# A change to a kernel

A Trainium2 kernel in Tile for eight cores. Each change is traced through the code before it is run; then its result is given, and at the end why.

## The reference

~~~python
import numpy as np
import jax
import jax.numpy as jnp
def _softmax(x, axis=-1):
    return jax.nn.softmax(x, axis=axis)
def _gelu(x):
    return jax.nn.gelu(x, approximate=True)
def _silu(x):
    return jax.nn.silu(x)
def _sigmoid(x):
    return jax.nn.sigmoid(x)
def _layernorm(x, axis=-1, eps=1e-05):
    m = jnp.mean(x, axis=axis, keepdims=True)
    v = jnp.var(x, axis=axis, keepdims=True)
    return (x - m) / jnp.sqrt(v + eps)
def _scatter_add(tgt, idx, src, axis=0):
    return tgt.at[idx].add(src)
def _segment_sum(src, seg, n):
    return jax.ops.segment_sum(src, seg, n)
kernel_name = 'mk_flamingo_gated_d1_seqx_r4_c52141'
def setup_float32(seed: int=0):
    np.random.seed(seed)
    _w = jnp.asarray
    def _rec_inputs():
        import jax
        import jax.numpy as jnp
        _rk = jax.random.key(0)
        x = 7.22e-05 + 1 * jax.random.normal(jax.random.fold_in(_rk, 1), (8, 256, 512), jnp.float32)
        _lenS = 256 - jax.random.randint(jax.random.fold_in(_rk, 7), (8,), 0, max(1, 256 // 4) + 1, jnp.int32)
        _lenS2 = 256 - jax.random.randint(jax.random.fold_in(_rk, 8), (8,), 0, max(1, 256 // 4) + 1, jnp.int32)
        _ctx_512P = jax.random.normal(jax.random.fold_in(_rk, 11), (8, 16, 128), jnp.float32)
        _ctx_512c = jax.random.dirichlet(jax.random.fold_in(_rk, 511), 0.3 * jnp.ones((16,), jnp.float32), (8, 256))
        _ctx_512t = jnp.einsum('bsk,bkd->bsd', _ctx_512c, _ctx_512P)
        _ctx_512t = _ctx_512t * jax.lax.rsqrt(jnp.mean(jnp.square(_ctx_512t)) + 1e-12) * 0.953939
        ctx_512 = -0.000514642 + 1.00011 * (_ctx_512t + 0.3 * jax.random.normal(jax.random.fold_in(_rk, 611), (8, 256, 128), jnp.float32))
        _g = jax.random.normal(jax.random.fold_in(_rk, 9001), (2, 1), jnp.float32)
        _g = jnp.sign(_g) * jnp.maximum(jnp.abs(_g), 1.0) + (_g == 0) * 1.0
        g_xattn = _g[0]
        g_ffn = _g[1]
        return (x, ctx_512, g_xattn, g_ffn)
    x, ctx_512, g_xattn, g_ffn = _rec_inputs()
    def _L0_xattn_setup():
        import jax, jax.numpy as jnp
        import numpy as np
        import math
        NUM_Q_HEADS = 32
        NUM_KV_HEADS = 8
        key = jax.random.key(0)
        k1, k2, k3 = jax.random.split(key, 3)
        B, S, E = (2, 512, 512)
        kv_E = NUM_KV_HEADS * (E // NUM_Q_HEADS)
        q = jax.random.normal(k1, (B, S, E), dtype=jnp.float32)
        k = jax.random.normal(k2, (B, S, kv_E), dtype=jnp.float32)
        v = jax.random.normal(k3, (B, S, kv_E), dtype=jnp.float32)
        return {'q': q, 'k': k, 'v': v}
    _L0_xattn_all = _L0_xattn_setup()
    _L0_xattn_in = {k: v for k, v in _L0_xattn_all.items() if k in ()}
    del _L0_xattn_all
    def _L0_ffn_setup():
        import jax, jax.numpy as jnp
        import numpy as np
        HIDDEN = 512
        INTER = 1408
        B, S = (2, 512)
        def _ternary(key, shape):
            return jax.random.randint(key, shape, -1, 2).astype(jnp.float32)
        key = jax.random.key(0)
        ks = jax.random.split(key, 7)
        x = jax.random.normal(ks[0], (B, S, HIDDEN), dtype=jnp.float32)
        gate_w = _ternary(ks[1], (INTER, HIDDEN))
        up_w = _ternary(ks[2], (INTER, HIDDEN))
        down_w = _ternary(ks[3], (HIDDEN, INTER))
        gate_s = jax.random.uniform(ks[4], (INTER,), minval=0.01, maxval=0.1, dtype=jnp.float32)
        up_s = jax.random.uniform(ks[5], (INTER,), minval=0.01, maxval=0.1, dtype=jnp.float32)
        down_s = jax.random.uniform(ks[6], (HIDDEN,), minval=0.01, maxval=0.1, dtype=jnp.float32)
        return {'x': x, 'gate_w': gate_w, 'up_w': up_w, 'down_w': down_w, 'gate_s': gate_s, 'up_s': up_s, 'down_s': down_s}
    _L0_ffn_all = _L0_ffn_setup()
    _L0_ffn_in = {k: v for k, v in _L0_ffn_all.items() if k in ('gate_w', 'up_w', 'down_w', 'gate_s', 'up_s', 'down_s')}
    del _L0_ffn_all
    return {'x': x, 'ctx_512': ctx_512, 'g_xattn': g_xattn, 'g_ffn': g_ffn, 'L0_ffn_gate_w': _L0_ffn_in['gate_w'], 'L0_ffn_up_w': _L0_ffn_in['up_w'], 'L0_ffn_down_w': _L0_ffn_in['down_w'], 'L0_ffn_gate_s': _L0_ffn_in['gate_s'], 'L0_ffn_up_s': _L0_ffn_in['up_s'], 'L0_ffn_down_s': _L0_ffn_in['down_s']}
def reference_float32(x, ctx_512, g_xattn, g_ffn, L0_ffn_gate_w, L0_ffn_up_w, L0_ffn_down_w, L0_ffn_gate_s, L0_ffn_up_s, L0_ffn_down_s):
    import jax
    import jax.numpy as jnp
    def _L0_xattn_ref(q, k, v):
        import jax, jax.numpy as jnp
        import numpy as np
        import math
        NUM_Q_HEADS = 32
        NUM_KV_HEADS = 8
        B, S, E = q.shape
        H, KV = (NUM_Q_HEADS, NUM_KV_HEADS)
        D = E // H
        G = H // KV
        scale = math.sqrt(D)
        qh = q.reshape(B, S, KV, G, D).transpose(0, 2, 3, 1, 4)
        kh = k.reshape(B, S, KV, D).transpose(0, 2, 1, 3)
        vh = v.reshape(B, S, KV, D).transpose(0, 2, 1, 3)
        scores = jnp.einsum('bkgsd,bktd->bkgst', qh, kh) / scale
        weights = jax.nn.softmax(scores, axis=-1)
        out = jnp.einsum('bkgst,bktd->bkgsd', weights, vh)
        return out.transpose(0, 3, 1, 2, 4).reshape(B, S, E)
    def _L0_ffn_ref(x, gate_w, up_w, down_w, gate_s, up_s, down_s):
        import jax, jax.numpy as jnp
        import numpy as np
        HIDDEN = 512
        INTER = 1408
        B, S = (2, 512)
        def _ternary(key, shape):
            return jax.random.randint(key, shape, -1, 2).astype(jnp.float32)
        b, s, h = x.shape
        xf = x.reshape(b * s, h)
        g = jnp.einsum('th,ih->ti', xf, gate_w) * gate_s
        u = jnp.einsum('th,ih->ti', xf, up_w) * up_s
        hdn = jax.nn.silu(g) * u
        out = jnp.einsum('ti,hi->th', hdn, down_w) * down_s
        return out.reshape(b, s, -1)
    x = x + jnp.tanh(g_xattn[0]) * _L0_xattn_ref(_layernorm(x, axis=-1), ctx_512, ctx_512)
    x = x + jnp.tanh(g_ffn[0]) * _L0_ffn_ref(_layernorm(x, axis=-1), L0_ffn_gate_w, L0_ffn_up_w, L0_ffn_down_w, L0_ffn_gate_s, L0_ffn_up_s, L0_ffn_down_s)
    return x
_drawn_inputs = setup_float32
def setup_float32(seed=0):
    import zlib
    import numpy as np
    out = dict(_drawn_inputs(seed))
    spreads = {}
    factors = {}
    for name, (base, spread) in spreads.items():
        noise = np.random.default_rng([zlib.crc32(name.encode()), seed]).standard_normal(out[name].shape)
        drawn = base * np.exp(spread * noise) if base else spread * noise
        out[name] = jnp.asarray(drawn.astype(out[name].dtype))
    for name, factor in factors.items():
        out[name] = (out[name] * factor).astype(out[name].dtype)
    return out
def setup_inputs():
    return {k: jnp.asarray(v).astype(jnp.bfloat16) for k, v in setup_float32(0).items()}
def reference(**inputs):
    out = reference_float32(**{k: v.astype(jnp.float32) for k, v in inputs.items()})
    return jax.tree.map(lambda v: v.astype(jnp.bfloat16), out)
~~~

## The kernel

This version passes the check below.

~~~python
import concourse.bass as bass
from concourse import mybir
from concourse.libnrt import (
    PhysicalAddress,
    get_dma_mask_from_physical,
    logical_to_physical_core_id,
)
F32 = mybir.dt.float32
BF16 = mybir.dt.bfloat16
ALU = mybir.AluOpType
AF = mybir.ActivationFunctionType
ENG = mybir.EngineType
BRANCH = (ENG.PE, ENG.Activation, ENG.DVE, ENG.Pool, ENG.SP)
N_CORES = 8
GROUPS = [list(range(N_CORES))]
EPS = 1e-5
NT = 11
K_NORM2 = 170.0
def input_shard_spec():
    cores = ("core_a", "core_b", "hbm")
    return {
        "x": (cores, None, None),
        "ctx_512": (cores, None, None),
    }
def kernel(tc, ins, outs):
    nc = tc.nc
    x, ctx = ins["x"], ins["ctx_512"]
    gw, uw, dw = ins["L0_ffn_gate_w"], ins["L0_ffn_up_w"], ins["L0_ffn_down_w"]
    gs, us, ds = ins["L0_ffn_gate_s"], ins["L0_ffn_up_s"], ins["L0_ffn_down_s"]
    out = outs[0]
    with (
        tc.tile_pool(name="one", bufs=1) as one,
        tc.tile_pool(name="work", bufs=2) as work,
        tc.tile_pool(name="small", bufs=4) as small,
        tc.tile_pool(name="pp", bufs=3) as pp,
        tc.tile_pool(name="psc", bufs=2, space=bass.MemoryType.PSUM) as psc,
        tc.tile_pool(name="pgu", bufs=2, space=bass.MemoryType.PSUM) as pgu,
        tc.tile_pool(name="pm", bufs=2, space=bass.MemoryType.PSUM) as pm,
    ):
        x_sb = one.tile([128, 2, 512], BF16, name="x_sb")
        ctx_sb = one.tile([128, 2, 8, 16], BF16, name="ctx_sb")
        s_rows = one.tile([2 * NT, 128], BF16, name="s_rows")
        s_col = one.tile([128, 2 * NT], F32, name="s_col")
        h_col = one.tile([128, NT], F32, name="h_col")
        c_col = one.tile([128, NT], F32, name="c_col")
        ds_row = one.tile([128, 512], BF16, name="ds_row")
        ds_tg = one.tile([128, 512], BF16, name="ds_tg")
        g_t = one.tile([128, 4, NT * 128], BF16, name="g_t")
        u_t = one.tile([128, 4, NT * 128], BF16, name="u_t")
        d_t = one.tile([128, NT, 512], BF16, name="d_t")
        d_s = one.tile([128, NT, 512], BF16, name="d_s")
        g_in = one.tile([128, 2], BF16, name="g_in")
        tg_x = one.tile([128, 1], F32, name="tg_x")
        sq = one.tile([128, 16, 16], F32, name="sq")
        norm2 = one.tile([128, 16], F32, name="norm2")
        too_long = one.tile([128, 16], BF16, name="too_long")
        flag = one.tile([1, 1], mybir.dt.int32, name="flag")
        tg = one.tile([128, 2], F32, name="tg")
        ones = one.tile([128, 128], BF16, name="ones")
        ident = one.tile([128, 128], BF16, name="ident")
        neg_half = one.tile([128, 1], F32, name="neg_half")
        v_aug = one.tile([128, 2, 8, 17], BF16, name="v_aug")
        knat = one.tile([128, 2, 4 * 144], BF16, name="knat")
        km = one.tile([128, 4, 2, 128], BF16, name="km")
        recv = [
            one.tile([128, 8, n], BF16, name=f"recv{i}") for i, n in enumerate((512, 256, 256))
        ]
        class LayerNorm:
            def __init__(self, name, chunks):
                self.name, self.chunks = name, chunks
                self.st = small.tile([128, chunks, 6], F32, name=f"st_{name}", tag="st")
            def stats(self, i, src):
                nc.vector.bn_stats(self.st[:, i], src)
            def aggregate(self):
                self.mv = small.tile([128, 2], F32, name=f"mv_{self.name}", tag="mv")
                self.ve = small.tile([128, 1], F32, name=f"ve_{self.name}", tag="ve")
                nc.vector.bn_aggr(self.mv[:], self.st[:])
                nc.vector.tensor_scalar(self.ve[:], self.mv[:, 1:2], EPS, None, ALU.add)
            def rstd(self):
                self.rs = small.tile([128, 1], F32, name=f"rs_{self.name}", tag="rs")
                nc.gpsimd.tensor_tensor(self.rs[:], self.ve[:], neg_half[:], ALU.pow)
            def apply(self, dst, src):
                nc.vector.tensor_scalar(
                    dst, src, self.mv[:, 0:1], self.rs[:, 0:1], ALU.subtract, ALU.mult
                )
        kps, qt = {}, {}
        def bank(shape, dtype, name):
            whole = pm.tile([128, 512 if dtype == F32 else 1024], dtype, name=name, tag="m")
            n = 1
            for d in shape[1:]:
                n *= d
            flat = whole[0 : shape[0], 0:n]
            if len(shape) == 2:
                return flat
            dims = "abc"[: len(shape) - 1]
            sizes = {d: e for d, e in zip(dims[1:], shape[2:])}
            return flat.rearrange(f"p ({' '.join(dims)}) -> p {' '.join(dims)}", **sizes)
        def keys_transposed(half):
            kps[half] = bank([128, 2, 2, 128], BF16, f"kps{half}")
            for j in range(2):
                for t in range(2):
                    lo = 128 * (2 * half + j)
                    nc.tensor.transpose(kps[half][:, j, t], knat[:, t, lo : lo + 128], ident[:])
        spare, sc_of, p_of, pv_of, x1_of, ln_of = {}, {}, {}, {}, {}, {}
        def unit(i):
            return i // 8, (i % 8) // 2, i % 2
        def scores(i):
            s, j, t = unit(i)
            sc_of[i] = psc.tile([128, 2, 4, 128], F32, name=f"sc{i}", tag="sc")
            for h in range(2):
                rows = slice(64 * h, 64 * (h + 1))
                nc.tensor.matmul(
                    sc_of[i][:, h], lhsT=km[rows, j, t], rhs=qt[s][rows], start=True, stop=True
                )
        def exponent(i):
            p_of[i] = pp.tile([128, 2, 4, 128], BF16, name=f"p{i}", tag="p")
            nc.scalar.activation(p_of[i][:], sc_of[i][:], AF.Exp, scale=0.25)
        def values(i):
            s, j, t = unit(i)
            if t == 0:
                both = bank([128, 512], F32, f"pv{s}{j}")
                pv_of[s, j] = both[:, 0:136].rearrange("p (n e) -> p n e", e=17)
                spare[s, j] = both[:, 256:512].rearrange("p (n e) -> p n e", e=128)
            for h in range(2):
                for g in range(4):
                    nc.tensor.matmul(
                        pv_of[s, j][:, 4 * h + g], lhsT=p_of[i][:, h, g],
                        rhs=v_aug[:, t, j + 4 * h], start=t == 0 and h == 0 and g == 0,
                        stop=t == 1, skip_group_check=True,
                    )
        def pair(t, j):
            return t.rearrange("p (h j e) -> p h j e", h=2, j=4)[:, :, j]
        def finalize(s, j):
            pv = pv_of[s, j]
            if j == 0:
                x1_of[s] = one.tile([128, 512], F32, name=f"x1_{s}")
                ln_of[s] = LayerNorm(f"f{s}", 8)
            rec = small.tile([128, 8, 1], F32, name=f"rec{s}{j}", tag="rec")
            nc.vector.reciprocal(rec[:], pv[:, :, 16:17])
            at = work.tile([128, 8, 16], F32, name=f"at{s}{j}", tag="at")
            nc.vector.tensor_tensor(
                at[:], pv[:, :, 0:16], rec[:].to_broadcast([128, 8, 16]), ALU.mult
            )
            nc.vector.scalar_tensor_tensor(
                pair(x1_of[s][:], j), at[:].rearrange("p (h g) d -> p h (g d)", h=2), tg_x[:],
                pair(x_sb[:, s], j), ALU.mult, ALU.add,
            )
            pair_stats(s, j)
        def pair_stats(s, j):
            for h in range(2):
                ln_of[s].stats(2 * j + h, pair(x1_of[s][:], j)[:, h])
        def subtract_max():
            q_half = one.tile([128, 2, 2, 4, 128], BF16, name="q_half")
            nc.vector.memset(q_half[:], 0.0)
            for s in range(2):
                for h in range(2):
                    rows = slice(64 * h, 64 * (h + 1))
                    nc.vector.tensor_copy(q_half[rows, s, h], qt[s][rows])
            pv = pv_of[1, 0][:, 0:2]
            with tc.For_i(0, 4, name="pairs") as j:
                for s, h, g0 in [(s, h, g0) for s in range(2) for h in range(2) for g0 in (0, 2)]:
                    sn = pgu.tile([128, 2, 256], F32, name=f"sn{s}{h}{g0}", tag="gu")
                    for n in range(2):
                        nc.tensor.matmul(
                            sn[:, n], lhsT=q_half[:, s, h, g0 + n],
                            rhs=km[:, bass.ds(j, 1)].rearrange("p c t k -> p (c t k)"),
                            start=True, stop=True,
                        )
                    top = small.tile([128, 2], F32, name=f"top{s}{h}{g0}", tag="top")
                    nc.vector.tensor_reduce(
                        out=top[:], in_=sn[:], axis=mybir.AxisListType.X, op=ALU.max
                    )
                    bias = small.tile([128, 2], F32, name=f"bias{s}{h}{g0}", tag="bias")
                    nc.vector.tensor_scalar(bias[:], top[:], -0.25, None, ALU.mult)
                    pn = work.tile([128, 2, 256], BF16, name=f"pn{s}{h}{g0}", tag="pn")
                    for n in range(2):
                        nc.scalar.activation(
                            pn[:, n], sn[:, n], AF.Exp, bias=bias[:, n : n + 1], scale=0.25
                        )
                    pt_ps = pgu.tile([128, 2, 2, 128], BF16, name=f"pt_ps{s}{h}{g0}", tag="gu")
                    for n in range(2):
                        for t in range(2):
                            nc.tensor.transpose(
                                pt_ps[:, n, t], pn[:, n, 128 * t : 128 * (t + 1)], ident[:]
                            )
                    pt = work.tile([128, 2, 2, 128], BF16, name=f"pt{s}{h}{g0}", tag="pt")
                    nc.vector.tensor_copy(pt[:], pt_ps[:])
                    for n in range(2):
                        for t in range(2):
                            nc.tensor.matmul(
                                pv[:, n], lhsT=pt[:, n, t],
                                rhs=v_aug[:, t, bass.ds(j + 4 * h, 1)].rearrange("p c e -> p (c e)"),
                                start=t == 0, stop=t == 1,
                            )
                    rec = small.tile([128, 2, 1], F32, name=f"recx{s}{h}{g0}", tag="recx")
                    nc.vector.reciprocal(rec[:], pv[:, :, 16:17])
                    at = work.tile([128, 2, 16], F32, name=f"atx{s}{h}{g0}", tag="atx")
                    nc.vector.tensor_tensor(
                        at[:], pv[:, :, 0:16], rec[:].to_broadcast([128, 2, 16]), ALU.mult
                    )
                    cols = x_sb[:, s, bass.ds(64 * j + (256 * h + 16 * g0), 32)]
                    nc.vector.scalar_tensor_tensor(
                        cols, at[:].rearrange("p h d -> p (h d)"), tg[:, 0:1], cols,
                        ALU.mult, ALU.add,
                    )
            for i in (11, 12):
                nc.scalar.activation(
                    sc_of[i][:].rearrange("p h g q -> p (h g q)"),
                    x_sb[:].rearrange("p s e -> p (s e)"), AF.Copy, scale=0.0,
                )
            nc.vector.memset(qt[1][:], 0.0)
            nc.vector.memset(tg_x[:], 0.0)
            nc.vector.memset(pv_of[1, 0], 1.0)
            nc.vector.memset(pv_of[1, 1], 1.0)
            for j in range(4):
                nc.vector.tensor_copy(pair(x1_of[0][:], j), pair(x_sb[:, 0], j))
                pair_stats(0, j)
        zq = {}
        def queries_apply(s):
            zq[s] = work.tile([128, 4, 8, 16], BF16, name=f"zq{s}", tag="zq")
            src = x_sb[:, s].rearrange("p (c g d) -> p c g d", c=8, g=4)
            dst = zq[s][:].rearrange("p g c d -> p c g d")
            for g in (slice(0, 2), slice(2, 4)) if s == 0 else (slice(0, 4),):
                lns[s].apply(dst[:, :, g], src[:, :, g])
        def queries_transpose(s):
            qt[s] = one.tile([128, 4, 128], BF16, name=f"qt{s}")
            n = 2 if s == 0 else 4
            for g0 in range(0, 4, n):
                ps = pgu.tile([128, n, 128], BF16, name=f"qps{s}{g0}", tag="gu")
                for g in range(n):
                    nc.tensor.transpose(
                        ps[:, g], zq[s][:, g0 + g].rearrange("p c d -> p (c d)"), ident[:]
                    )
                nc.vector.tensor_copy(qt[s][:, g0 : g0 + n], ps[:])
        with tc.manual_schedule():
            nc.sync.dma_start(out=x_sb[:, 0], in_=x[0, 0:128, :])
            nc.scalar.dma_start(
                out=ctx_sb[:], in_=ctx[0].rearrange("(t p) (k d) -> p t k d", p=128, d=16)
            )
            nc.vector.memset(ones[:], 1.0)
            nc.vector.memset(neg_half[:], -0.5)
            nc.sync.dma_start(out=x_sb[:, 1], in_=x[0, 128:256, :])
            warm = small.tile([128, 1], F32, name="warm", tag="warm")
            nc.scalar.activation(warm[:], neg_half[:], AF.Exp)
            for i in range(3):
                lo, hi = 512 * i, min(512 * (i + 1), NT * 128)
                k0, k1 = 4 * i, min(4 * (i + 1), NT)
                nc.sync.dma_start_transpose(
                    out=d_t[:, k0:k1], in_=dw[:, 128 * k0 : 128 * k1]
                )
                for src, dst in ((gw, g_t), (uw, u_t)):
                    nc.sync.dma_start_transpose(out=dst[:, :, lo:hi], in_=src[lo:hi, :])
            nc.gpsimd.affine_select(
                out=ident[:], in_=ones[:], pattern=[[-1, 128]], compare_op=ALU.is_equal,
                fill=0.0, base=0, channel_multiplier=1,
            )
            for i, name in enumerate(("g_xattn", "g_ffn")):
                nc.gpsimd.dma_start(
                    out=g_in[:, i : i + 1],
                    in_=ins[name][:].unsqueeze(0).to_broadcast([128, 1]),
                )
            nc.gpsimd.dma_start(out=ds_row[:], in_=ds[:].unsqueeze(0).to_broadcast([128, 512]))
            for w, src in enumerate((gs, us)):
                nc.gpsimd.dma_start(
                    out=s_rows[NT * w : NT * (w + 1), :],
                    in_=src.rearrange("(k p) -> k p", p=128),
                )
            nc.vector.memset(knat[:], 0.0)
            nc.vector.memset(v_aug[:, :, :, 16:17], 1.0)
            heat = psc.tile([128, 4, 128], F32, name="heat", tag="sc")
            def warm_up(n, to, start):
                nc.tensor.matmul(
                    to, lhsT=ones[:], rhs=ones[:].unsqueeze(1).to_broadcast([128, n, 128]),
                    start=start, stop=True, skip_group_check=not start,
                )
            for i in range(7):
                warm_up(4, heat[:], True)
            lns = [LayerNorm(f"q{s}", 1) for s in range(2)]
            lns[0].stats(0, x_sb[:, 0])
            for h in range(2):
                nc.vector.tensor_copy(
                    knat[:].rearrange("p t (j e) -> p t j e", e=144)[:, :, :, 64 * h : 64 * h + 16],
                    ctx_sb[:, :, 4 * h : 4 * h + 4],
                )
            lns[0].aggregate()
            lns[0].rstd()
            nc.gpsimd.tensor_copy(v_aug[:, :, :, 0:16], ctx_sb[:])
            for half in range(2):
                keys_transposed(half)
                nc.scalar.copy(km[:, 2 * half : 2 * half + 2], kps[half])
            warm_up(2, heat[:, 0:2], True)
            queries_apply(0)
            queries_transpose(0)
            scores(0)
            exponent(0)
            scores(1)
            nc.scalar.activation(tg[:], g_in[:], AF.Tanh)
            nc.gpsimd.tensor_copy(tg_x[:], tg[:, 0:1])
            nc.gpsimd.tensor_tensor(
                sq[:], ctx_sb[:].rearrange("p t k d -> p (t k) d"),
                ctx_sb[:].rearrange("p t k d -> p (t k) d"), ALU.mult,
            )
            lns[1].stats(0, x_sb[:, 1])
            lns[1].aggregate()
            lns[1].rstd()
            queries_apply(1)
            nc.gpsimd.tensor_scalar(ds_tg[:], ds_row[:], tg[:, 1:2], None, ALU.mult)
            def scale_down(k0, k1):
                for k in range(k0, k1):
                    nc.gpsimd.tensor_tensor(d_s[:, k], d_t[:, k], ds_tg[:], ALU.mult)
            scale_down(0, 5)
            nc.vector.tensor_reduce(
                out=norm2[:], in_=sq[:], axis=mybir.AxisListType.X, op=ALU.add
            )
            nc.vector.tensor_scalar(too_long[:], norm2[:], K_NORM2, None, ALU.is_gt)
            for i in range(8):
                if i:
                    exponent(i)
                scores(i + 2)
                values(i)
                warm_up(2, spare[unit(i)[:2]], False)
                if i % 2:
                    finalize(*unit(i)[:2])
                if i == 2:
                    queries_transpose(1)
                if i == 3:
                    s_ps = pgu.tile([128, 2 * NT], BF16, name="s_ps", tag="gu")
                    nc.tensor.transpose(s_ps[:], s_rows[:], ident[0 : 2 * NT, 0 : 2 * NT])
                    nc.vector.tensor_copy(s_col[:], s_ps[:])
                    nc.vector.tensor_scalar(h_col[:], s_col[:, 0:NT], 0.5, None, ALU.mult)
                    nc.vector.tensor_tensor(c_col[:], h_col[:], s_col[:, NT:], ALU.mult)
                if i == 3:
                    fl_ps = pgu.tile([1, 16], F32, name="fl_ps", tag="gu")
                    nc.tensor.matmul(
                        fl_ps[:], lhsT=ones[:, 0:1], rhs=too_long[:], start=True, stop=True
                    )
                    nc.vector.tensor_reduce(
                        out=flag[:], in_=fl_ps[:], axis=mybir.AxisListType.X, op=ALU.max
                    )
            def gate_up(w, k, b):
                return (g_t, u_t)[w][:, b, 128 * k : 128 * (k + 1)]
            groups = [(s, k, min(k + 2, NT)) for s in range(2) for k in range(0, NT, 2)]
            gu_of, zt_of, zf_of = {}, {}, {}
            hdn = [one.tile([128, NT, 128], BF16, name=f"hdn{s}") for s in range(2)]
            pieces = []
            halves = [slice(256 * n, 256 * (n + 1)) for n in range(2)]
            def normalize(s):
                zf_of[s] = work.tile([128, 512], BF16, name=f"zf{s}", tag="z")
                for cols in halves:
                    ln_of[s].apply(zf_of[s][:, cols], x1_of[s][:, cols])
            def transpose_z(s):
                if s not in zt_of:
                    zt_of[s] = one.tile([128, 4, 128], BF16, name=f"zt{s}")
                for n in range(2):
                    if s == 0:
                        ps = pgu.tile([128, 2, 128], BF16, name=f"zps{s}{n}", tag="gu")
                    else:
                        ps = bank([128, 2, 128], BF16, f"zps{s}{n}")
                    for b in range(2):
                        lo = 128 * (2 * n + b)
                        nc.tensor.transpose(ps[:, b], zf_of[s][:, lo : lo + 128], ident[:])
                    nc.vector.tensor_copy(zt_of[s][:, 2 * n : 2 * n + 2], ps[:])
            def multiply(n, only=None, redo=False):
                s, k0, k1 = groups[n]
                pool, tag = ((pgu, "gu"), (psc, "sc"))[n in (3, 4, 7, 8, 11)]
                if only in (None, 0) and not redo:
                    gu_of[n] = pool.tile([128, 2, 2, 128], F32, name=f"gu{n}", tag=tag)
                for k in range(k0, k1) if only is None else (k0 + only,):
                    for w in range(2):
                        for b in range(4):
                            nc.tensor.matmul(
                                gu_of[n][:, w, k - k0], lhsT=gate_up(w, k, b),
                                rhs=zt_of[s][:, b], start=b == 0, stop=b == 3,
                            )
            def gate(n):
                s, k0, k1 = groups[n]
                if s:
                    si = small.tile([128, 2, 128], F32, name=f"si{n}", tag="th")
                    for k in range(k0, k1):
                        nc.scalar.activation(
                            si[:, k - k0], gu_of[n][:, 0, k - k0], AF.Silu,
                            scale=s_col[:, k : k + 1],
                        )
                    for k in range(k0, k1):
                        nc.vector.scalar_tensor_tensor(
                            hdn[s][:, k], si[:, k - k0], s_col[:, NT + k : NT + k + 1],
                            gu_of[n][:, 1, k - k0], ALU.mult, ALU.mult,
                        )
                    return
                th = small.tile([128, 2, 128], F32, name=f"th{n}", tag="th")
                for k in range(k0, k1):
                    nc.scalar.activation(
                        th[:, k - k0], gu_of[n][:, 0, k - k0], AF.Tanh, scale=h_col[:, k : k + 1]
                    )
                w = k1 - k0
                nc.vector.scalar_tensor_tensor(
                    th[:, 0:w], th[:, 0:w], 1.0, gu_of[n][:, 0, 0:w], ALU.add, ALU.mult
                )
                for k in range(k0, k1):
                    nc.vector.scalar_tensor_tensor(
                        hdn[s][:, k], th[:, k - k0], c_col[:, k : k + 1],
                        gu_of[n][:, 1, k - k0], ALU.mult, ALU.mult,
                    )
            def project(s, lo, hi):
                yo = bank([128, hi - lo], F32, f"yo{s}{lo}")
                for k in range(NT):
                    nc.tensor.matmul(
                        yo, lhsT=hdn[s][:, k], rhs=d_s[:, k, lo:hi],
                        start=k == 0, stop=k == NT - 1,
                    )
                o = one.tile([128, hi - lo], BF16, name=f"o{s}{lo}")
                nc.vector.tensor_tensor(o[:], yo, x1_of[s][:, lo:hi], ALU.add)
                pieces.append((s, lo, hi, o))
            ln_of[0].aggregate()
            ln_of[0].rstd()
            scale_down(5, 10)
            normalize(0)
            for i in range(8, 16):
                exponent(i)
                if i in (13, 15):
                    gate((i - 13) // 2)
                if i + 2 < 16:
                    scores(i + 2)
                if i == 9:
                    unsafe = nc.values_load(flag[:], engines=BRANCH, min_val=0, max_val=128)
                values(i)
                if i < 11:
                    warm_up(2, spare[unit(i)[:2]], False)
                if i == 10:
                    transpose_z(0)
                    with tc.If(unsafe > 0, name="long_keys"):
                        subtract_max()
                        ln_of[0].aggregate()
                        ln_of[0].rstd()
                        normalize(0)
                        transpose_z(0)
                    finalize(1, 0)
                if i >= 11:
                    multiply((i - 11) // 2, (i - 11) % 2)
                    if i % 2:
                        finalize(*unit(i)[:2])
            multiply(2, 1)
            ln_of[1].aggregate()
            ln_of[1].rstd()
            scale_down(10, NT)
            multiply(3)
            gate(2)
            multiply(4)
            normalize(1)
            gate(3)
            multiply(5)
            transpose_z(1)
            gate(4)
            gate(5)
            multiply(6)
            project(0, 0, 512)
            for n in range(6, 12):
                if n + 1 < 12:
                    multiply(n + 1)
                gate(n)
            project(1, 0, 256)
            project(1, 256, 512)
            with tc.collective(
                replica_groups=GROUPS, shared_outs=[r[:] for r in recv], sems=6
            ) as cc:
                for arm in tc.SwitchCoreId([ENG.Pool, ENG.SP, ENG.Activation], n=256):
                    r = arm.logical % N_CORES
                    base = arm.logical - r
                    par = arm.node_id_4
                    me = arm.pa.phys
                    def phys(q):
                        return logical_to_physical_core_id(base + q, par, trn_type="TRN2")
                    ph0 = phys(0)
                    pa0 = PhysicalAddress.from_phys(ph0, node_id=par)
                    groups = ((1, 4), (4, 8))
                    if r == 0:
                        cc.wait_entry_barrier(synchronizes=[t[:] for t in recv])
                    for i, (s, lo, hi, o) in enumerate(pieces):
                        if r:
                            cc.remote_dma(
                                recv[i][:, r], o[:], remote_sem=cc.sems[2 * i + (r >= 4)],
                                pid=pa0.pnc, routing_id=pa0.rid,
                                dma_engine_mask=get_dma_mask_from_physical(me, ph0),
                            )
                            continue
                        dst = out[:, 128 * s : 128 * (s + 1), lo:hi].rearrange("r p e -> p r e")
                        nc.sync.dma_start(out=dst[:, 0], in_=o[:])
                        for j, (r0, r1) in enumerate(groups):
                            total = sum(
                                get_dma_mask_from_physical(phys(q), ph0).bit_count()
                                for q in range(r0, r1)
                            )
                            cc.wait_inc(cc.sems[2 * i + j], total, acquire=[recv[i][:, r0:r1]])
                            queue = nc.scalar if i and j else nc.sync
                            queue.dma_start(out=dst[:, r0:r1], in_=recv[i][:, r0:r1])
~~~

## The check

Each version is built for the chip and then run in the instruction-level simulator with its race detector on. The run must end, and the outputs must be finite and agree with the reference within bounds. A version can fail by a data race, a semaphore race, a deadlock, NaN or inf, wrong values, a read of memory that it has not written, or a refusal by the build. The simulator fills memory that was never written with NaN and refuses most reads of bytes that still belong to an earlier tile. Tile gives a tile its slot at its first write; tiles of one tag take their slots in the order in which the code first writes them, while other ready work may be reordered; a deadlock over slots is found when the kernel is built.

## Change 1, to the kernel above

~~~diff
--- before.py
+++ after.py
@@ -115,12 +115,15 @@
         def exponent(i):
             p_of[i] = pp.tile([128, 2, 4, 128], BF16, name=f"p{i}", tag="p")
             nc.scalar.activation(p_of[i][:], sc_of[i][:], AF.Exp, scale=0.25)
+        def new_pair(s, j):
+            if (s, j) not in pv_of:
+                both = bank([128, 512], F32, f"pv{s}{j}")
+                pv_of[s, j] = both[:, 0:136].rearrange("p (n e) -> p n e", e=17)
+                spare[s, j] = both[:, 136:512].rearrange("p (n e) -> p n e", e=94)
         def values(i):
             s, j, t = unit(i)
             if t == 0:
-                both = bank([128, 512], F32, f"pv{s}{j}")
-                pv_of[s, j] = both[:, 0:136].rearrange("p (n e) -> p n e", e=17)
-                spare[s, j] = both[:, 256:512].rearrange("p (n e) -> p n e", e=128)
+                new_pair(s, j)
             for h in range(2):
                 for g in range(4):
                     nc.tensor.matmul(
@@ -267,14 +270,14 @@
                 )
             nc.vector.memset(knat[:], 0.0)
             nc.vector.memset(v_aug[:, :, :, 16:17], 1.0)
-            heat = psc.tile([128, 4, 128], F32, name="heat", tag="sc")
-            def warm_up(n, to, start):
+            heat = psc.tile([128, 4, 94], F32, name="heat", tag="sc")
+            def warm_up(to, start=False):
                 nc.tensor.matmul(
-                    to, lhsT=ones[:], rhs=ones[:].unsqueeze(1).to_broadcast([128, n, 128]),
+                    to, lhsT=ones[:], rhs=ones[:, 0:94].unsqueeze(1).to_broadcast([128, 4, 94]),
                     start=start, stop=True, skip_group_check=not start,
                 )
-            for i in range(7):
-                warm_up(4, heat[:], True)
+            for i in range(9):
+                warm_up(heat[:], start=True)
             lns = [LayerNorm(f"q{s}", 1) for s in range(2)]
             lns[0].stats(0, x_sb[:, 0])
             for h in range(2):
@@ -288,12 +291,15 @@
             for half in range(2):
                 keys_transposed(half)
                 nc.scalar.copy(km[:, 2 * half : 2 * half + 2], kps[half])
-            warm_up(2, heat[:, 0:2], True)
+            warm_up(heat[:], start=True)
             queries_apply(0)
             queries_transpose(0)
             scores(0)
             exponent(0)
             scores(1)
+            new_pair(0, 0)
+            for i in range(5):
+                warm_up(spare[0, 0], start=True)
             nc.scalar.activation(tg[:], g_in[:], AF.Tanh)
             nc.gpsimd.tensor_copy(tg_x[:], tg[:, 0:1])
             nc.gpsimd.tensor_tensor(
@@ -318,7 +324,7 @@
                     exponent(i)
                 scores(i + 2)
                 values(i)
-                warm_up(2, spare[unit(i)[:2]], False)
+                warm_up(spare[unit(i)[:2]])
                 if i % 2:
                     finalize(*unit(i)[:2])
                 if i == 2:
@@ -345,12 +351,12 @@
             pieces = []
             halves = [slice(256 * n, 256 * (n + 1)) for n in range(2)]
             def normalize(s):
-                zf_of[s] = work.tile([128, 512], BF16, name=f"zf{s}", tag="z")
+                if s not in zf_of:
+                    zf_of[s] = work.tile([128, 512], BF16, name=f"zf{s}", tag="z")
                 for cols in halves:
                     ln_of[s].apply(zf_of[s][:, cols], x1_of[s][:, cols])
             def transpose_z(s):
-                if s not in zt_of:
-                    zt_of[s] = one.tile([128, 4, 128], BF16, name=f"zt{s}")
+                zt_of[s] = one.tile([128, 4, 128], BF16, name=f"zt{s}")
                 for n in range(2):
                     if s == 0:
                         ps = pgu.tile([128, 2, 128], BF16, name=f"zps{s}{n}", tag="gu")
@@ -417,28 +423,28 @@
             normalize(0)
             for i in range(8, 16):
                 exponent(i)
-                if i in (13, 15):
-                    gate((i - 13) // 2)
+                if i == 14:
+                    gate(0)
                 if i + 2 < 16:
                     scores(i + 2)
                 if i == 9:
                     unsafe = nc.values_load(flag[:], engines=BRANCH, min_val=0, max_val=128)
                 values(i)
                 if i < 11:
-                    warm_up(2, spare[unit(i)[:2]], False)
+                    warm_up(spare[unit(i)[:2]])
                 if i == 10:
-                    transpose_z(0)
                     with tc.If(unsafe > 0, name="long_keys"):
                         subtract_max()
                         ln_of[0].aggregate()
                         ln_of[0].rstd()
                         normalize(0)
-                        transpose_z(0)
+                    transpose_z(0)
                     finalize(1, 0)
                 if i >= 11:
                     multiply((i - 11) // 2, (i - 11) % 2)
                     if i % 2:
                         finalize(*unit(i)[:2])
+            gate(1)
             multiply(2, 1)
             ln_of[1].aggregate()
             ln_of[1].rstd()
~~~

### Trace

1. Inventory, in diff order.
 - `new_pair`: makes a pair's `pm` bank (tag `m`) once. `spare` becomes columns 136:512 viewed as [4, 94].
 - `values`: calls `new_pair` at t == 0.
 - `heat`: [128, 4, 94] F32, tag `sc`. `warm_up(to, start=False)` always streams 4×94 columns. Nine calls replace seven.
 - One full `heat` warm-up comes after the keys. Then `new_pair(0, 0)` and five `start=True` warm-ups into `spare[0, 0]` follow `scores(1)`.
 - Loop warm-ups use the new signature with start False.
 - `normalize` keeps one `zf` tile per s. `transpose_z` makes `zt` unconditionally.
 - `gate(0)` moves from i=13 to i=14, and `gate(1)` from i=15 to after the loop.
 - `transpose_z(0)` is called once, after the `If`, instead of before it and inside it.

2. Shapes. 512-136 = 376 = 4·94, so `rearrange("p (n e) -> p n e", e=94)` divides. The start is 136·4 = 544 bytes and the end is 2048, so the view stays in the bank and is 4-byte aligned. The accumulator uses 8·17 = 136 columns, 0..135, so the regions are disjoint. The moving operand `ones[:, 0:94].unsqueeze(1).to_broadcast([128, 4, 94])` is bf16 with 376 columns, under 512. Output and moving shapes agree, and lhsT `ones` gives 128 rows. `heat` takes 1504 bytes in a two-bank `sc` slot. PSUM stays 2·2 + 2 + 2 = 8 banks.

3. Does a warm-up with `start=True` in the pair's bank destroy a sum? By the Trainium skill's PSUM page, `first_mm` clears the bits of the whole 2 KiB bank over the written quadrants. The five calls run before any `values(0)` matmul. On TensorE, matmuls complete in program order, so `values(0)` comes later. Its h=0, g=0 matmul has `start=t == 0 and h == 0 and g == 0`, which clears the bank again; the other seven find clear bits at their own 17 columns and overwrite.

4. Later trips. i=0: `warm_up(spare[0,0])` with start False finds clear bits and overwrites columns 136..511, setting bits there only. i=1: `values(1)` has t=1 and start False, so it adds over columns 0..135; the warm-up adds 128 to each element of spare. Nothing clears the pair's bits between t=0 and t=1. i=10: unit is (1,1,0), `new_pair(1,1)` makes the bank, and the warm-up follows. From i=11 there is no warm-up. Spare is never read, and its sums of 128 stay finite.

5. Is a bank made twice or found missing? `values(0)` calls `new_pair(0, 0)`, the key exists, and the early bank is kept. Every other pair is made at even i. `pv_of`, `spare` and `bank` exist before the first call, and `unit(i)[:2]` matches the tuple keys.

6. `pm` slots, two of them: kps0, kps1, pv00, pv01, pv02. pv00 is now first written by the five warm-ups, still after both keys tiles. It takes kps0's slot, freed by `nc.scalar.copy(km[:, 0:2], kps[0])`, which is ahead of these warm-ups and needs only transposes already issued. pv01 at i=2 takes kps1's. pv02 at i=4 needs `finalize(0, 0)` at i=1. pv12 at i=12 needs `finalize(1, 0)` at i=10. No wait points backwards.

7. Could a wider warm-up collide with VectorE reading the pair? At i=1 the order is `values`, `warm_up`, `finalize(0,0)`; the next PE writes in that bank belong to pv02, after release. Pair (1,0) has its last warm-up at i=9 and is read after the `If`; i=10's warm-up goes to pair (1,1). The tile dependencies by bank order the warm-up against the read.

8. `sc` slots: heat, sc0, sc1. sc1 needs heat's slot. The last heat write is the single warm-up before `scores(0)`; the new five avoid heat, so its release is not delayed past `scores(1)`.

9. `transpose_z(0)` after the `If`. Who writes `zf_of[0]` first? `normalize(0)` before the second loop. On the untaken path the transposes read that. On the taken path the guard `if s not in zf_of` makes the inner call rewrite the same tile from the new `mv` and `rs`, so the transposes see the right bytes either way. Without that guard, an inner tile would be read after an untaken branch; the guard closes it. `zt0` is written once and read by `multiply(0, 0)` at i=11, afterwards.

10. Which path does the input take? Context elements have mean square near 1, so norm squared over 16 dims is near 16, far below 170. The branch should be skipped, though it must build. Its sn and pt_ps tiles use `gu` slots freed by s_ps and fl_ps, both read on VectorE at i=3. The banks it memsets, pv10 and pv11, are both live, and so are sc11 and sc12 (`scores(12)` is issued at i=10 before the branch). Unchanged.

11. `gu` slots after the branch: zps00, zps01, gu0 (i=11), gu1 (i=13), gu2 (i=15). Each zps is freed by its VectorE copy. gu2 needs gu0's release: `gate(0)` at i=14 stands before `multiply(2, 0)`. Its input is complete, since `multiply(0, 1)` ran at i=12. Does delaying `gate(1)` block anything? gu3 and gu4 are in `sc` slots from sc14 and sc15, released by exponents 14 and 15. gu5 needs gu1, and `gate(1)` is before `multiply(5)`; `multiply(1, 1)` was at i=14. gu6 needs gu2, gated before; gu7 needs gu3, gated; gu8 gu4; gu9 gu5; gu10 gu6; gu11 gu7. All gates precede those writes.

12. Engine cycles. At i=15 PE runs `values(15)` then `multiply(2, 0)`, VectorE runs `finalize(1, 3)` then gate 1. `multiply(2, 0)` waits on gate 0, whose VectorE work is ahead of that finalize, and `finalize` waits on `values(15)`, already issued. ScalarE has exponent 15 before gate 1. At i=10 VectorE copies `zt`, then finalizes pair (1,0), and PE needs that only at i=12. No cycle appears.

13. Other pools. `zf` uses tag `z` twice with two slots. `th` and `si` share four slots, and each is consumed by its own gate. SBUF need falls by the removed inner allocations. The collective and its semaphores are untouched.

14. Weighing. No fault is found. The riskiest new access is the `start=True` warm-up inside pair (0,0)'s bank; it is closed by the fresh `start` in `values(0)`. Next is the shared `zf0` across the branch, closed by `if s not in zf_of`. The forecast is a pass, with residual doubt over how the builder handles slots across the branch.

Verdict before the run: it passes the check (chance of passing: 91 in 100).

### Result

The version passed the check.

## Why change 1 passed

A near version produced NaN or inf:

~~~text
concourse.bass_interp.WorkerFailure: Worker process crashed during simulation: 1 (exit code 1), 2 (exit code 1), 3 (exit code 1), 4 (exit code 1), 5 (exit code 1), 6 (exit code 1), 7 (exit code 1), 8 (exit code 1)
Worker 1 raised bass_rust.NonfiniteError: zps00_737 has 32768 nan elements, 100%
(The other workers' errors are in this exception's `raised`, and on stderr.)
~~~

From that version to this one:

~~~diff
--- before.py
+++ after.py
@@ -352,10 +352,10 @@
             halves = [slice(256 * n, 256 * (n + 1)) for n in range(2)]
             def normalize(s):
-                zf_of[s] = work.tile([128, 512], BF16, name=f"zf{s}", tag="z")
+                if s not in zf_of:
+                    zf_of[s] = work.tile([128, 512], BF16, name=f"zf{s}", tag="z")
                 for cols in halves:
                     ln_of[s].apply(zf_of[s][:, cols], x1_of[s][:, cols])
             def transpose_z(s):
-                if s not in zt_of:
-                    zt_of[s] = one.tile([128, 4, 128], BF16, name=f"zt{s}")
+                zt_of[s] = one.tile([128, 4, 128], BF16, name=f"zt{s}")
                 for n in range(2):
                     if s == 0:
~~~

`transpose_z(0)` now stands once, after the `long_keys` block, and reads whatever `zf_of[0]` names when the program is built. Python traces the inner `normalize(0)` whether or not the branch runs, so a fresh `work.tile` there would rebind that name to a tile written only on the taken path. `if s not in zf_of:` prevents it. The first `normalize(0)` creates and fills `zf0`, and the inner call only rewrites the same tile. Both paths therefore leave written bytes for the transposes.

The near version lacks that guard, and its message is `zps00_737 has 32768 nan elements, 100%`. `zps00` is [128, 2, 128], 32768 elements, the output of the first two transposes of `zf_of[0]`. All NaN fits a source never written, which the simulator fills with NaN, so the branch was very likely skipped; the message names neither the branch nor `zf0`. The other difference, the guard on `zt_of`, has no effect, since `transpose_z` runs once per `s`.

The kernel before the change also made a second tile inside the branch, but called `transpose_z(0)` before the block and again inside it, so each read followed its own write. The taken path was very likely not run. The deciding rule comes from the code, with the stated NaN fill.

On a chip. No chip run of this version is shown, and a pass in the simulator leaves that open.

The trace in hindsight. Step 9 decided it and named the near version's fault: "an inner tile would be read after an untaken branch". One step is false. Step 13 says "SBUF need falls by the removed inner allocations". The removed inner `zf0` had tag `z` in a pool with `bufs=2`, so that tag keeps two slots before and after, and the inner `zt0` was already guarded; those allocations save nothing. The pass settles, for the simulator, the doubt about slots across the branch and the early `new_pair(0, 0)` bank. It does not show the taken path's values.

To carry over. When a read moves from inside a conditional to after it, check that a helper called inside does not rebind the name to a new tile, so that the tile read is written on the skipped path too.
